# A change to a kernel

A Trainium2 kernel in raw Bass. Each change is traced through the code before it is run; then its result is given, and at the end why.

## The inputs

From the reference program:

~~~python
kernel_name = 'mk_conv_seq_d4_conv_nchw512_24daa1'
~~~

The reference program's inputs, by name, type and shape:

~~~text
x: float32 [2, 512, 32, 32]
L0_conv_bn1_g: float32 [512]
L0_conv_bn1_b: float32 [512]
L0_conv_bn2_g: float32 [512]
L0_conv_bn2_b: float32 [512]
L0_conv_qw: float32 [8, 64, 64]
L0_conv_kw: float32 [8, 64, 64]
L0_conv_vw: float32 [8, 64, 64]
L0_conv_out_w: float32 [512, 512]
L0_conv_out_b: float32 [512]
L0_conv_off_dw_w: float32 [64, 1, 6, 6]
L0_conv_off_dw_b: float32 [64]
L0_conv_off_pw_w: float32 [2, 64]
L0_conv_cpb_w1: float32 [2, 128]
L0_conv_cpb_b1: float32 [128]
L0_conv_cpb_w2: float32 [128, 128]
L0_conv_cpb_b2: float32 [128]
L0_conv_cpb_w3: float32 [128, 1]
L0_conv_cpb_b3: float32 [1]
L0_conv_mlp_w1: float32 [2048, 512]
L0_conv_mlp_b1: float32 [2048]
L0_conv_mlp_w2: float32 [512, 2048]
L0_conv_mlp_b2: float32 [512]
L1_conv_dw_w: float32 [256, 1, 3, 3]
L1_conv_dw_b: float32 [256]
L1_conv_pw_w: float32 [512, 256, 1, 1]
L1_conv_pw_b: float32 [512]
L1_conv_off_w: float32 [18, 512, 3, 3]
L1_conv_off_b: float32 [18]
L1_conv_dc_w: float32 [512, 512, 3, 3]
L1_conv_dc_b: float32 [512]
L1_conv_ln_g: float32 [512]
L1_conv_ln_b: float32 [512]
L1_conv_a_dw_w: float32 [256, 1, 3, 3]
L1_conv_a_dw_b: float32 [256]
L1_conv_a_pw_w: float32 [512, 256, 1, 1]
L1_conv_a_pw_b: float32 [512]
L2_conv_wq: float32 [64, 512]
L2_conv_bq: float32 [64]
L2_conv_wk: float32 [64, 512]
L2_conv_bk: float32 [64]
L2_conv_wv: float32 [512, 512]
L2_conv_bv: float32 [512]
L2_conv_gamma: float32 [1]
L3_conv_gn_scale: float32 [512]
L3_conv_gn_bias: float32 [512]
L3_conv_W_qkv: float32 [512, 1536]
L3_conv_b_qkv: float32 [1536]
L3_conv_W_out: float32 [512, 512]
L3_conv_b_out: float32 [512]
~~~

## The kernel

This version passes the check below. Parts that the changes do not touch are left out, as marked.

~~~python
from contextlib import ExitStack
import math
import numpy as np
import concourse.bass as bass
from concourse import mybir
F32 = mybir.dt.float32
F32R = mybir.dt.float32r
BF16 = mybir.dt.bfloat16
I32 = mybir.dt.int32
U32 = mybir.dt.uint32
ALU = mybir.AluOpType
ACT = mybir.ActivationFunctionType
AX = mybir.AxisListType
P = 128
B, C, H, W = 2, 512, 32, 32
HW = H * W
TOK = B * HW
CT = C // P
NF = 512
NT = TOK // NF
GROUPS, DH = 8, 64
PAIRS = CT * B
NJ = 64
HID = 4 * C
class Scope:
    used = []
    def __init__(self, nc, stack, tag):
        self.nc, self.stack, self.tag = nc, stack, tag
    def sb(self, name, shape, dt=F32, side=None):
        return self.stack.enter_context(self.nc.sbuf_tensor(f"{self.tag}_{name}", shape, dt, side=side))
    def ps(self, name, shape):
        return self.stack.enter_context(self.nc.psum_tensor(f"{self.tag}_{name}", shape, F32))
    def sem(self, name):
        sem = self.stack.enter_context(self.nc.semaphore(f"{self.tag}_{name}"))
        self.used.append(sem)
        return sem
    def block(self):
        return self.stack.enter_context(self.nc.Block())
def clear_semaphores(nc):
    with nc.Block() as block:
        @block.gpsimd
        def _(pool):
            for sem in Scope.used:
                pool.sem_clear(sem)
    Scope.used.clear()
def layer0_sampling(nc, d, g):
    with ExitStack() as stack:
        s = Scope(nc, stack, "smp")
        Q, KBD, VBD, POS, PX, W1P = g["Q"], g["KBD"], g["VBD"], g["POS"], g["POSX"], g["W1P"]
        vec, ident = g["vec"], g["ident"]
        V = g["V"]
        XN = g["X"]
        QW = s.sb("qw", [P, CT, P])
        KW = s.sb("kw", [P, CT, P])
        VW = s.sb("vw", [P, CT, DH])
        PR = H + 4
        QP = s.sb("qpad", [P, PAIRS * PR + 4, W + 2])
        s1 = s.sb("s1", [P, CT])
        OFF = s.sb("off", [P, PAIRS * 9, 8])
        PWB = s.sb("pwb", [P, 2, 2, P])
        GP = s.sb("gpix", [P, 2, PAIRS * 2 * NJ])
        TH = GP[:].rearrange("p a (r h j) -> p a r h j", r=PAIRS, h=2)
        VG = s.sb("vgrid", [P, 2, PAIRS * 2 * NJ])
        OFG = VG[:, 0, 0:PAIRS * NJ]
# ... lines 65 to 77 stand in the diff
                                                        s.sem("pwb_ready"), s.sem("off_mm"), s.sem("tanh_done"))
        grid, hx_a, hx_ready, hy_a, hy_ready, sm_ready = (s.sem("grid"), s.sem("hx_a"), s.sem("hx_ready"),
                                                          s.sem("hy_a"), s.sem("hy_ready"), s.sem("sm_ready"))
        xt_mm, xt_ready = s.sem("xt_mm"), s.sem("xt_ready")
        kv_mm, kv_ready, k_mm, kbd_ready, v_mm, vbd_ready = (s.sem("kv_mm"), s.sem("kv_ready"), s.sem("k_mm"),
                                                             s.sem("kbd_ready"), s.sem("v_mm"), s.sem("vbd_ready"))
        qflat = QP[:].rearrange("p h w -> p (h w)")
        U = [qflat[:, i * P * 32:(i + 1) * P * 32].rearrange("p (g q) -> p g q", q=32) for i in range(2)]
        NTM = qflat[:, 2 * P * 32:2 * P * 32 + P * 8].rearrange("p (g e) -> p g e", e=8)
        REST = qflat[:, 2 * P * 32 + P * 8:2 * P * 32 + P * 13].rearrange("p (k m) -> p k m", m=P)
        NTB, W1R, W1S = REST[:, 0, :], REST[:, 1:3, :], REST[:, 3:5, :]
        UB = s.sb("ub", [P, P, 32], BF16)
        W1F = s.sb("w1f", [P, P])
        W1B = s.sb("w1b", [P, 3, P], BF16)
        pos_step, pos_abs, pos_ln, pos_sgn, w1_step = (s.sem("pos_step"), s.sem("pos_abs"), s.sem("pos_ln"),
                                                       s.sem("pos_sgn"), s.sem("w1_step"))
        block = s.block()
        NQ = CT * NT
        @block.sync
# ... lines 97 to 129 stand in the diff
                    i = t * NT + n
                    if i >= 4:
                        pe.wait_ge(q_ready, i - 3)
# ... lines 133 to 138 stand in the diff
                if i >= 2:
                    pe.wait_ge(xt_ready, i - 1)
                for k in range(4):
                    col = b * HW + (half * 4 + k) * P
                    mm = pe.transpose(pt[:, i % 2, k, :], XN[:, t, col:col + P], ident[:])
                mm.then_inc(xt_mm, 1)
            pe.wait_ge(gelu_done, 1)
            pe.wait_ge(pwb_ready, 4)
            pe.wait_ge(q_ready, NQ)
            for xy in range(2):
                for gh in range(2):
# ... lines 150 to 165 stand in the diff
            mm.then_inc(k_mm, 1)
            for pr in range(PAIRS):
                for gh in range(2):
                    r = slice(gh * DH, gh * DH + DH)
                    mm = pe.matmul(pt[r, pr % 2, pr // 2, 0:DH] if gh == 0 else pq[r, pr % 2, pr // 2 * DH:pr // 2 * DH + DH],
                                   KV[r, pr, :], VW[r, pr // B, :], start=True, stop=True)
# ... lines 172 to 177 stand in the diff
                act.copy(Q[:, t, n * NF:(n + 1) * NF], pq[:, i % 4, :]).then_inc(q_ready, 1)
            for i in range(PAIRS * 2):
# ... lines 180 to 186 stand in the diff
            for xy in range(2):
                for gh in range(2):
                    act.wait_ge(off_mm, xy * 2 + gh + 1)
                    act.activation(TH[:, xy, :, gh, :], pq[:, xy * 2 + gh, :].rearrange("p (a j) -> p a j", j=NJ),
                                   ACT.Tanh).then_inc(tanh_done, 1)
            act.wait_ge(grid, 7)
            act.activation(HX[:], GP[:, 0, :], ACT.Abs, bias=V("neg_px")).then_inc(hx_a, 1)
# ... lines 194 to 200 stand in the diff
                    act.activation(U[1], U[1], ACT.Ln, bias=1.0).then_inc(pos_ln, 1)
                    act.activation(U[0], U[0], ACT.Sign).then_inc(pos_sgn, 1)
                if c >= 2:
                    act.wait_ge(sm_ready, c - 1)
                act.activation(HYA[:, c % 2, :], GP[:, 1, :], ACT.Abs, bias=V("neg_py", c)).then_inc(hy_a, 1)
                act.wait_ge(hy_a, c + 1)
                act.activation(HYA[:, c % 2, :], HYA[:, c % 2, :], ACT.Relu, bias=1.0, scale=-1.0
                               ).then_inc(hy_ready, 1)
        @block.vector
        def _(v):
# ... lines 211 to 236 stand in the diff
                    else:
# ... lines 238 to 244 stand in the diff
                src = src[:, :] if part == 0 else src
                v.tensor_copy(W1B[:, part, :], src).then_inc(w1_step, 1)
                n += 1
                v.wait_ge(w1_step, n)
                if part < 2:
                    v.tensor_tensor(W1R[:, part, :], src, W1B[:, part, :], ALU.subtract).then_inc(w1_step, 1)
                    n += 1
                    v.wait_ge(w1_step, n)
            v.tensor_scalar(W1S[:, 0, :], W1B[:, 0, :], V("w_part", 0), None, ALU.mult).then_inc(w1_step, 1)
            n += 1
            for part in (1, 2):
                v.wait_ge(w1_step, n)
                v.scalar_tensor_tensor(W1S[:, part % 2, :], W1B[:, part, :], V("w_part", part), W1S[:, 1 - part % 2, :],
# ... lines 258 to 263 left out
            jg = vec[:, V.at["j_grid"]:V.at["j_grid"] + 2 * NJ].rearrange("p (a j) -> p a j", a=2)
            for xy in range(2):
                th = TH[:, xy].rearrange("p a g j -> p (a g) j")
                v.scalar_tensor_tensor(VG[:, xy, :].rearrange("p (a j) -> p a j", j=NJ), th, 4.0,
                                       jg[:, xy, :].unsqueeze(1).broadcast_to([P, 2 * PAIRS, NJ]),
# ... lines 269 to 281 left out
                                   ).then_inc(pos_step, 1)
            v.wait_ge(pos_step, 2)
            v.tensor_tensor(NTM, VG[:, 0, :].rearrange("p (g e) -> p g e", e=8),
                            vec[:, V.at["j_mask"]:V.at["j_mask"] + 8].unsqueeze(1).broadcast_to([P, P, 8]),
                            ALU.mult).then_inc(pos_step, 1)
            v.wait_ge(pos_step, 3)
            v.tensor_reduce(NTB, NTM, AX.X, ALU.add).then_inc(pos_step, 1)
            v.wait_ge(pos_step, 4)
# ... lines 290 to 295 stand in the diff
            n = 6
            for part in range(3):
# ... lines 298 to 303 stand in the diff
                else:
                    v.scalar_tensor_tensor(POS[:], UB[:], V("u_part", part), POS[:], ALU.mult, ALU.add).then_inc(pos_step, 1)
                n += 1
                if part < 2:
                    v.tensor_tensor(U[0], U[0], UB[:], ALU.subtract).then_inc(pos_step, 1)
                    n += 1
            v.wait_ge(pos_step, n)
            v.tensor_scalar(PX[:], POS[:], V("axis_mask", 0), None, ALU.mult).then_inc(pos_step, 1)
            v.wait_ge(pos_step, n + 1)
            v.tensor_scalar(POS[:], POS[:], V("axis_mask", 1), None, ALU.mult).then_inc(pos_step, 1)
            v.wait_ge(kv_mm, 1)
            v.tensor_copy(KV, pk[:]).then_inc(kv_ready, 1)
            v.wait_ge(k_mm, 1)
            for gh in range(2):
                r = slice(gh * DH, gh * DH + DH)
                v.tensor_scalar(KBD[r, :, gh * NJ:(gh + 1) * NJ], po[r, :].rearrange("p (a j) -> p a j", j=NJ),
                                DH ** -0.5, None, ALU.mult).then_inc(kbd_ready, 1)
            v.wait_ge(v_mm, 1)
            for gh in range(2):
                r = slice(gh * DH, gh * DH + DH)
                for par in range(2):
                    src = pt[r, par, :, 0:DH] if gh == 0 else pq[r, par, 0:4 * DH].rearrange("p (a o) -> p a o", o=DH)
                    v.tensor_copy(VBD[r, par:PAIRS:2, gh * DH:(gh + 1) * DH], src).then_inc(vbd_ready, 1)
def layer0_bias(nc, d, g):
    with ExitStack() as stack:
        s = Scope(nc, stack, "cpb")
        POS, POSX, W1P, V = g["POS"], g["POSX"], g["W1P"], g["V"]
        KPI = 16
        ITERS = GROUPS * B * NJ // KPI
# ... lines 333 to 345 left out
        w_in, split, win_zero, win_ready = s.sem("w_in"), s.sem("split"), s.sem("win_zero"), s.sem("win_ready")
# ... lines 347 to 362 left out
        def quad_of(quad):
            c, half = divmod(quad, 2)
            return half, c // 2, c % 2, c
        def spread(eng, group, slot):
            eng.tensor_tensor(EXP[:, slot].rearrange("p (y x) -> p y x", x=W),
                              POSX[:, group, :].broadcast_to([P, H, W]),
                              POS[:, group, :].rearrange("p o y -> p y o").broadcast_to([P, H, W]),
# ... lines 370 to 372 left out
        def _(sp):
# ... lines 374 to 378 left out
            sp.dma_start(W2F[:], d["cpb_w2"]).then_inc(w_in, 16)
# ... lines 380 to 384 left out
            store(slice(ITERS, ITERS + 1))
# ... lines 386 to 388 left out
        def _(pool):
            for slot in range(2):
                spread(pool, slice(slot, slot + 1), slot)
# ... lines 392 to 402 left out
        def _(pe):
            def layer1(quad):
                half, slot, j, _ = quad_of(quad)
                for r in range(4):
                    rows = slice(32 * r, 32 * r + 32)
                    mm = pe.matmul(z1[:, r, :], W1P[rows, j, :], EXP[rows, slot, half * NF:(half + 1) * NF],
# ... lines 409 to 486 left out
        def _(v):
# ... lines 488 to 495 left out
            v.wait_ge(w_in, 16)
# ... lines 497 to 518 left out
def layer0_attention(nc, d, g):
    with ExitStack() as stack:
        s = Scope(nc, stack, "att")
        Q, KBD, VBD, AO, ident = g["Q"], g["KBD"], g["VBD"], g["AO"], g["ident"]
        NC = HW // P
        qf, af = Q[:].rearrange("p t n -> p (t n)"), AO[:].rearrange("p t n -> p (t n)")
        BS = s.sb("bs", [P, 3, HW])
        E = s.sb("e", [P, 3, NC * 2, NJ])
# ... lines 527 to 538 left out
        def _(sp):
            for a in range(PAIRS):
# ... lines 541 to 546 left out
            for u in range(3):
                sp.wait_ge(bias_in[u], 16 * len(range(u, PAIRS, 3)))
        @block.tensor
        def _(pe):
            def products(a):
# ... lines 552 to 554 left out
                for c in range(NC):
                    pe.matmul(ps[:, a % 2, c, :], qf[:, a * HW + c * P:a * HW + (c + 1) * P], KBD[:, a, :],
                              start=True, stop=False)
                    mm = pe.matmul(ps[:, a % 2, c, :], BS[:, a % 3, c * P:(c + 1) * P], ident[:], start=False, stop=True)
                mm.then_inc(sim_mm, 1)
            def turn(a):
# ... lines 561 to 563 left out
                for c in range(NC):
                    mm = pe.transpose(pa[:, c, :], E[:, a % 3, 2 * c:2 * c + 2, :].rearrange("p h j -> p (h j)"), ident[:])
                    if c % 4 == 3:
                        mm.then_inc(at_mm, 1)
            def values(a):
                for n in range(2):
# ... lines 570 to 572 left out
                    pe.matmul(pv[:, n, :], VBD[:, a, :], AT[:, a % 2, n * NF:(n + 1) * NF], start=True, stop=True
# ... lines 574 to 576 left out
            for a in range(PAIRS):
                if a + 2 < PAIRS:
# ... lines 579 to 582 left out
            values(PAIRS - 1)
        @block.vector
        def _(v):
            def shift(a):
                u = a % 2
                sim = ps[:, u].rearrange("p c (h j) -> p (c h) j", j=NJ)
# ... lines 589 to 593 left out
                v.tensor_tensor(E[:, a % 3], sim, MX[:, u, :].unsqueeze(2).broadcast_to([P, NC * 2, NJ]), ALU.subtract
                                ).then_inc(shifted, 1)
            def divide(a):
# ... lines 597 to 602 left out
                v.tensor_tensor(E[:, a % 3], E[:, a % 3], SU[:, u, :].unsqueeze(2).broadcast_to([P, NC * 2, NJ]), ALU.mult
# ... lines 604 to 606 left out
            for a in range(PAIRS):
                divide(a)
                if a + 2 < PAIRS:
                    shift(a + 2)
        @block.scalar
        def _(act):
# ... lines 613 to 620 left out
            for a in range(PAIRS):
                if a + 1 < PAIRS:
# ... lines 623 to 631 left out
            outputs(PAIRS - 1)
def layer0_mlp(nc, d, g):
    with ExitStack() as stack:
        s = Scope(nc, stack, "mlp")
        X, AO, WO, W1, W2, V = g["X"], g["AO"], g["WO"], g["W1"], g["W2"], g["V"]
# ... lines 637 to 645 left out
        py = s.ps("py", [P, CT, NF])
# ... lines 647 to 665 left out
        def _(pe):
            def three(out, i, cols, xa, xb, first, last):
# ... lines 668 to 670 left out
                return pe.matmul(out, a, xb, start=False, stop=last)
# ... lines 672 to 674 left out
            with pe.Fori(0, NT) as n:
# ... lines 676 to 678 left out
                def second(m):
# ... lines 680 to 683 left out
                    for o in range(CT):
                        if m == 0:
                            pe.wait_ge(y_ready, n * CT + o + 1)
                        mm = three(py[:, o, :], i, slice(o * P, (o + 1) * P), HA[:, m % 2, :], HB[:, m % 2, :],
                                   m == 0, m == HT - 1)
                    mm.then_inc(h_free, 1)
                for m in range(CT):
                    pe.wait_ge(hid_ready, n * HT + m + 1)
                    for k in range(CT):
# ... lines 693 to 696 left out
                        mm = three(ph[:, m, :], k, slice(m * P, (m + 1) * P), AA[:, k, :], AB[:, k, :], k == 0, k == CT - 1)
                    mm.then_inc(proj_mm, 1)
                for m in range(HT):
# ... lines 700 to 705 left out
                    for k in range(CT):
# ... lines 707 to 709 left out
                        mm = three(ph[:, m % 4, :], i, slice(k * P, (k + 1) * P), XA[:, k, :], XB[:, k, :],
# ... lines 711 to 716 left out
        def _(act):
            act.sem_inc(hid_ready, 4)
            with act.Fori(0, NT) as n:
# ... lines 720 to 753 left out
        def _(pool):
            with pool.Fori(0, NT) as n:
# ... lines 756 to 759 left out
        def _(v):
# ... lines 761 to 764 left out
            with v.Fori(0, NT) as n:
# ... lines 766 to 796 left out
def layer1(nc, d, g):
    with ExitStack() as stack:
        s = Scope(nc, stack, "dc")
        X, GATE, V, ident, WX = g["X"], g["GATE"], g["V"], g["ident"], g["X_AS_WEIGHTS"]
        HP = H + 4
        TAPS, K2 = 9, 2
        CHUNKS = HW // P
        S = NT * TAPS * 4
        SLOTS, GR, YR = 3, 4, 4
        def early(*tiles):
            with ExitStack() as room:
                t = Scope(nc, room, "dc")
                return [t.sb(*tile) for tile in tiles]
        PW, junk = early(("pw", [P, K2, C]), ("junk", [P, HW]))
        DH = s.sb("dh", [P, CT, TOK], F32R)
# ... lines 812 to 816 left out
        XP, OFW, DG, APW = early(("xp", [P, K2 * B, H + 2, W + 2]), ("ofw", [P, CT, TAPS, 32]), ("dg", [P, TAPS, P]),
# ... lines 818 to 823 left out
        ST = s.sb("st", [P, CT, NT, 6])
# ... lines 825 to 827 left out
        OT = s.sb("ot", [P, NT, 18, 4])
        A = {n: s.sb(n, [P, S]) for n in ("py", "px", "fy", "fx", "gy", "gx")}
# ... lines 830 to 835 left out
        LM, LR, LN = (s.sb("lm", [P, NT, 4, 2]), s.sb("lr", [P, NT, 4]), s.sb("ln", [P, NT, 4]))
        py = s.ps("py4", [P, CT, NF])
        pn = s.ps("pn", [P, CT, NF])
        po, pg, pt = pn[:, 0, :], pn[:, 1, :], pn[:, 2, :]
        x_spill = nc.dram_tensor("x_spill", (P, CT * TOK), F32).ap()
        table = [[nc.dram_tensor(f"conv_out{u}{b}", (HP * HP, C), F32).ap() for b in range(B)] for u in range(SLOTS)]
# ... lines 842 to 845 left out
        in_a, w_in, grid_in, dcb_in = s.sem("in_a"), s.sem("w_in"), s.sem("grid_in"), s.sem("dcb_in")
        spilled, wr_in = s.sem("spilled"), s.sem("wr_in")
        zeroed, xp_ready, dw_step = s.sem("zeroed"), s.sem("xp_ready"), s.sem("dw_step")
        edged, dg_ready, dw_mm, dw_ready, one_ready = (s.sem("edged"), s.sem("dg_ready"), s.sem("dw_mm"), s.sem("dw_ready"),
# ... lines 850 to 862 left out
        part, sampled = s.sem("part"), s.sem("sampled")
# ... lines 864 to 869 left out
        LAST = [(PLACE[TAPS - 1, n // 2]) * CHUNKS + (n % 2) * 4 + 4 for n in range(NT)]
# ... lines 871 to 873 left out
        def _(sp):
# ... lines 875 to 885 left out
            sp.wait_ge(zeroed, 3)
            for k in range(CT):
                sp.dma_start(OFW[:, k, :, 0:18], d["off_wT"].rearrange("t (k p) o -> k p t o", p=P)[k]).then_inc(w_in, 16)
            edge = 2 * HP + 2
            gaps = H - 1
            for u in range(SLOTS):
                for b in range(B):
                    rows = table[u][b]
                    sp.dma_start(rows[0:edge, :], ZERO[0:edge, :]).then_inc(borders, 16)
                    sp.dma_start(rows[HP * HP - edge:, :], ZERO[0:edge, :]).then_inc(borders, 16)
                    middle = rows[edge + W:edge + W + gaps * HP, :].rearrange("(y x) c -> y x c", x=HP)[:, 0:4, :]
                    sp.dma_start(middle, ZERO[0:gaps, :].unsqueeze(1).broadcast_to([gaps, 4, C])).then_inc(borders, 16)
            weights(1)
            for i, (tap, b) in enumerate(ORDER):
# ... lines 900 to 902 left out
                for c in range(CHUNKS):
                    j = i * CHUNKS + c
                    sp.wait_ge(ys_ready, j + 1)
                    for y in range(4):
                        sp.dma_start(pixels[2 + c * 4 + y, 2:2 + W, :], YS[y * W:(y + 1) * W, j % YR, :]).then_inc(stored[j % YR], 16)
# ... lines 908 to 915 left out
        def _(pool):
            pool.memset(XP[:, :, 0:H + 2:H + 1, :], 0.0).then_inc(edged, 1)
            pool.memset(XP[:, :, 1:H + 1, 0:W + 2:W + 1], 0.0).then_inc(edged, 1)
            pool.memset(DP[:], 0.0).then_inc(zeroed, 1)
            pool.memset(OFW[:], 0.0).then_inc(zeroed, 1)
            pool.memset(ZERO[:], 0.0).then_inc(zeroed, 1)
# ... lines 922 to 948 left out
        def _(pe):
            pe.wait_ge(xp_ready, B * K2)
            pe.wait_ge(edged, 2)
            pe.wait_ge(dg_ready, TAPS)
            for half in range(2):
                for tap in range(TAPS):
                    ky, kx = divmod(tap, 3)
                    mm = pe.matmul(pn[:, half, :], DG[:, tap, :], XP[:, B * K2 - 1, ky + 16 * half:ky + 16 * half + 16, kx:kx + W],
# ... lines 957 to 959 left out
            for n in range(NT):
# ... lines 961 to 970 left out
            pe.wait_ge(w_in, 16 * CT)
            pe.wait_ge(d_ready, CT * B)
            for k in range(CT):
                for tap in range(TAPS):
                    ky, kx = divmod(tap, 3)
                    for n in range(NT):
                        b, half = divmod(n, 2)
                        mm = pe.matmul(po[32 * n:32 * n + 32, :], OFW[:, k, tap, :],
                                       DP[:, k, b, 1 + ky + 16 * half:17 + ky + 16 * half, 1 + kx:1 + kx + W],
# ... lines 980 to 982 left out
            for q in range(4):
                mm = pe.transpose(pt[:, q * P:(q + 1) * P], OF[:, q * P:(q + 1) * P], ident[:])
# ... lines 985 to 993 left out
            for i, (tap, b) in enumerate(ORDER):
                pe.wait_ge(wh_ready, tap + 1)
                pe.wait_ge(wl_ready, tap + 1)
                for c in range(CHUNKS):
                    j = i * CHUNKS + c
                    pixels = slice(b * HW + c * P, b * HW + (c + 1) * P)
# ... lines 1000 to 1007 left out
            for n in range(NT):
                for q in range(4):
                    pe.wait_ge(normed, n * 4 + q + 1)
                    for m in range(CT):
                        if q == 0 and n:
                            pe.wait_ge(sig, (n - 1) * CT + m + 1)
                        mm = pe.transpose(pn[:, m, q * P:(q + 1) * P], ACC[:, n * 4 + q, m * P:(m + 1) * P], ident[:])
                mm.then_inc(n_mm, 1)
                cols = slice(n * NF, (n + 1) * NF)
# ... lines 1017 to 1025 left out
        def _(act):
            for b, t in HALVES:
                act.copy(XP[:, t * B + b, 1:H + 1, 1:W + 1], X[:, t, b * HW:(b + 1) * HW].rearrange("p (h w) -> p h w", h=H)
                         ).then_inc(xp_ready, 1)
            for tap in range(TAPS):
                act.activation(DG[:, tap, :], ident[:], ACT.Copy, scale=V("dw_w", TAPS + tap)).then_inc(dg_ready, 1)
            act.copy(ONE[:], ident[:]).then_inc(one_ready, 1)
            for k in range(K2):
                for b in range(B):
                    act.activation(junk[:], X[:, K2 + k, b * HW:(b + 1) * HW], ACT.Copy, scale=1.0 / HW,
# ... lines 1036 to 1041 left out
            act.wait_ge(zeroed, 1)
# ... lines 1043 to 1050 left out
            for n in range(NT):
                b, half = divmod(n, 2)
                for m in range(CT):
                    act.wait_ge(pw_mm, n * CT + m + 1)
                    act.activation(DP[:, m, b, 2 + 16 * half:18 + 16 * half, 2:2 + W],
                                   py[:, m, :].rearrange("p (h w) -> p h w", w=W), ACT.Identity, bias=V("pw_b", m)
# ... lines 1057 to 1060 left out
            for b in range(B):
                for m in range(CT):
                    act.wait_ge(d_ready, b * CT + m + 1)
                    act.copy(DH[:, m, b * HW:(b + 1) * HW].rearrange("p (h w) -> p h w", h=H),
                             DP[:, m, b, 2:2 + H, 2:2 + W]).then_inc(dh_ready, 1)
# ... lines 1066 to 1069 left out
            act.activation(OF[:], po, ACT.Identity, bias=V("off_b")).then_inc(of_ready, 1)
# ... lines 1071 to 1075 left out
            def moments(n, q):
                i = n * 4 + q
                act.wait_ge(sampled, LAST[n] - 3 + q)
                act.activation(LJ[:], ACC[:, i, :], ACT.Copy, scale=-1.0 / C, accum_out=LM[:, n, q, 0:1]).then_inc(l_mean, 1)
# ... lines 1080 to 1083 left out
            def deviations(n):
                act.activation(LR[:, n, :], LM[:, n, :, 1], ACT.Sqrt, scale=1.0 / C, bias=V("eps5")).then_inc(l_std, 1)
                act.wait_ge(l_shift, n + 1)
                for q in range(4):
                    act.activation(ACC[:, n * 4 + q, :], ACC[:, n * 4 + q, :], ACT.Identity, scale=LR[:, n, q:q + 1],
                                   bias=LN[:, n, q:q + 1]).then_inc(normed, 1)
            def gates(n):
                act.wait_ge(n_mm, n + 1)
                for m in range(CT):
# ... lines 1093 to 1096 left out
                    act.activation(OUT[:, m, :], pn[:, m, :], ACT.Sigmoid, bias=V("ln_b", m), scale=V("ln_g", m)
# ... lines 1098 to 1110 left out
            for n in range(NT):
                for q in range(4) if n < NT - 1 else range(2, 4):
                    moments(n, q)
                deviations(n)
                if n == NT - 2:
                    moments(NT - 1, 0)
                    moments(NT - 1, 1)
                gates(n)
        @block.vector
        def _(v):
            v.wait_ge(edged, 2)
            for i, (b, t) in enumerate(HALVES[:-1]):
                v.wait_ge(xp_ready, i + 1)
                o = DW[:, t, b * HW:(b + 1) * HW].rearrange("p (h w) -> p h w", h=H)
                for tap in range(TAPS):
                    ky, kx = divmod(tap, 3)
                    src = XP[:, t * B + b, ky:ky + H, kx:kx + W]
# ... lines 1128 to 1132 left out
            for b in range(B):
                for half in range(2):
                    for m in range(CT):
                        v.wait_ge(d_raw, (b * 2 + half) * CT + m + 1)
                        v.bn_stats(ST[:, m, b * 2 + half, :], DP[:, m, b, 2 + 16 * half:18 + 16 * half, 2:2 + W]
# ... lines 1138 to 1144 left out
                for m in range(CT):
                    o = DP[:, m, b, 2:2 + H, 2:2 + W]
# ... lines 1147 to 1171 left out
            for name in "yx":
                v.tensor_scalar(A["p" + name][:], A["p" + name][:], -2.0, float(H), ALU.max, ALU.min).then_inc(at, 1)
# ... lines 1174 to 1217 left out
            def sample(u, tap, b, c):
# ... lines 1219 to 1222 left out
                for k in range(4):
                    if k:
                        v.wait_ge(part, u * 3 + k)
                    v.scalar_tensor_tensor(o, G[:, u % GR, k // 2, (k % 2) * C:(k % 2 + 1) * C], WT[:, k, col:col + 1],
                                           DCB[:] if tap == 0 and k == 0 else o, ALU.mult, ALU.add
                                           ).then_inc(part if k < 3 else sampled, 1)
# ... lines 1229 to 1270 left out
def layer2(nc, d, g):
    with ExitStack() as stack:
        s = Scope(nc, stack, "lin")
        X, V, ident = g["X"], g["V"], g["ident"]
        D, NC = DH, HW // P
# ... lines 1276 to 1295 left out
        w_in, one, q_mm, q_raw, k_mm, k_raw = (s.sem("w_in"), s.sem("one"), s.sem("q_mm"), s.sem("q_raw"),
                                               s.sem("k_mm"), s.sem("k_raw"))
        q_low, q_high, q_exp, q_ready = s.sem("q_low"), s.sem("q_high"), s.sem("q_exp"), s.sem("q_ready")
# ... lines 1299 to 1306 left out
        def _(sp):
            sp.dma_start(WQ[:], d["wqT"].rearrange("(k p) o -> p k o", p=P)).then_inc(w_in, 16)
            sp.dma_start(WK[:], d["wkT"].rearrange("(k p) o -> p k o", p=P)).then_inc(w_in, 16)
            sp.dma_start(WV[:], d["wvT"].rearrange("(k p) o -> p k o", p=P)).then_inc(w_in, 16)
            sp.dma_start(BK[:], d["bk_rows"]).then_inc(w_in, 16)
            sp.dma_start(BV[:], d["bv_rows"]).then_inc(w_in, 16)
            g["prefetch"](sp)
            sp.wait_ge(w_in, 80)
            g["prefetch_done"](sp)
        @block.tensor
        def _(pe):
            def queries(n):
                if n:
                    pe.wait_ge(q_raw, n)
                for k in range(CT):
                    mm = pe.matmul(pq[:], WQ[:, k, :], X[:, k, n * NF:(n + 1) * NF], start=(k == 0), stop=(k == CT - 1))
                mm.then_inc(q_mm, 1)
# ... lines 1324 to 1361 left out
            def outputs(b):
                pe.wait_ge(ksb_ready, b + 1)
                for n in range(2 * b, 2 * b + 2):
                    pe.wait_ge(q_ready, n + 1)
# ... lines 1366 to 1377 left out
            pe.wait_ge(w_in, 80)
# ... lines 1379 to 1397 left out
        def _(act):
            def keys(b):
                act.wait_ge(k_low, b + 1)
                act.activation(KM[:, b], KM[:, b], ACT.Exp, scale=PARAM).then_inc(k_exp, 1)
# ... lines 1402 to 1404 left out
            def query_exp(n):
                act.wait_ge(q_low, n + 1)
                act.activation(QM[:, n, :], QM[:, n, :], ACT.Exp, scale=PARAM).then_inc(q_exp, 1)
            act.wait_ge(w_in, 80)
# ... lines 1409 to 1423 left out
        def _(v):
            def outputs(b):
                for n in range(2 * b, 2 * b + 2):
# ... lines 1427 to 1429 left out
                    v.wait_ge(q_ready, n + 1)
# ... lines 1431 to 1437 left out
            v.wait_ge(w_in, 80)
            for b in range(B):
# ... lines 1440 to 1465 left out
                for n in range(2 * b, 2 * b + 2):
                    v.wait_ge(q_high, n + 1)
                    v.wait_ge(q_exp, n + 1)
                    v.tensor_tensor(QR[:, n, :], QR[:, n, :], QM[:, n, :], ALU.add).then_inc(q_ready, 1)
            outputs(B - 1)
def layer3_front(nc, d, g):
    with ExitStack() as stack:
        s = Scope(nc, stack, "gn")
        X, V = g["X"], g["V"]
        qk_parts, v_heads = g["qk_parts"], g["v_heads"]
        NC, HEADS, RING = HW // P, C // DH, 4
# ... lines 1477 to 1495 left out
        def _(sp):
# ... lines 1497 to 1513 left out
            for r in range(RING):
                sp.wait_ge(v_out[r], 16 * CHUNKS // RING)
                sp.wait_ge(part_out[r], 32 * NT * PER + 16)
# ... lines 1517 to 1541 left out
        def _(act):
# ... lines 1543 to 1545 left out
            for b in range(B):
                for m in range(2, CT):
                    act.activation(HN[:, m, b * HW:(b + 1) * HW], X[:, m, b * HW:(b + 1) * HW], ACT.Identity,
                                   bias=SH[:, m, b:b + 1], scale=RS[:, m, b:b + 1]).then_inc(hn_a, 1)
# ... lines 1550 to 1555 left out
        def _(v):
# ... lines 1557 to 1559 left out
            v.wait_ge(stats, CT * NT)
# ... lines 1561 to 1596 left out
def layer3_attention(nc, d, g):
    with ExitStack() as stack:
        s = Scope(nc, stack, "sa")
        AO, ident = g["AO"], g["ident"]
        qk_parts, v_heads = g["qk_parts"], g["v_heads"]
        af = AO[:].rearrange("p t n -> p (t n)")
        NC = HW // P
# ... lines 1604 to 1616 left out
        MM = s.sb("mm", [P, 2, UNITS], F32R)
# ... lines 1618 to 1622 left out
        po = s.ps("po", [P, 2, NF])
        pt, psm = s.ps("pt", [2 * UNITS, NF]), s.ps("psm", [P, NF])
        ones_set, rows_set, zeroed = s.sem("ones_set"), s.sem("rows_set"), s.sem("zeroed")
# ... lines 1626 to 1648 left out
        def _(sp):
            def load(pair):
                t, b = divmod(pair, B)
                j = pair % SLOTS
                q = [qk_parts[t, b, part].rearrange("(u e) n -> e u n", e=DH) for part in range(2)]
                k = [qk_parts[CT + t, b, part].rearrange("(u e) n -> e u n", e=DH) for part in range(2)]
                sp.dma_start(QA[0:DH, j].bitcast(F32), q[0]).then_inc(loaded[j], 16)
                sp.dma_start(KA[0:DH, j].bitcast(F32), k[0]).then_inc(loaded[j], 16)
                sp.dma_start(QA[DH:P, j].bitcast(F32), q[1]).then_inc(loaded[j], 16)
                sp.dma_start(KA[DH:P, j].bitcast(F32), k[0]).then_inc(loaded[j], 16)
                sp.dma_start(KB[0:DH, j].bitcast(F32), k[1]).then_inc(loaded[j], 16)
                sp.dma_start(QB[0:DH, j].bitcast(F32), q[0]).then_inc(loaded[j], 16)
                if pair >= SLOTS:
                    sp.dma_start(QB[DH:DH + 2, j].bitcast(F32), ZERO[:].unsqueeze(1).broadcast_to([2, 2, HW])
                                 ).then_inc(loaded[j], 16)
# ... lines 1664 to 1667 left out
            def maxima(pair):
                sp.wait_ge(mt_done, pair + 1)
                for u in range(2):
                    for part in range(2):
                        row, src = DH + part, (part * 2 + u) * NC
# ... lines 1673 to 1679 left out
            sp.wait_ge(zeroed, SLOTS + 1)
# ... lines 1681 to 1693 left out
        def _(pool):
            for j in range(SLOTS):
                pool.memset(KB[DH:DH + 2, j].rearrange("p u n -> p (u n)").bitcast(F32), -1.0).then_inc(rows_set, 1)
                pool.memset(QB[DH:DH + 2, j].rearrange("p u n -> p (u n)").bitcast(F32), 0.0).then_inc(zeroed, 1)
            pool.wait_ge(rows_set, SLOTS)
            pool.wait_ge(zeroed, SLOTS)
            pool.memset(ZERO[:], 0.0).then_inc(zeroed, 1)
            pool.wait_ge(zeroed, SLOTS + 1)
# ... lines 1702 to 1716 left out
        def _(pe):
# ... lines 1718 to 1727 left out
            def turn_maxima(pair):
# ... lines 1729 to 1731 left out
                pe.transpose(pt[:, 0:P], MM[:].rearrange("p a j -> p (a j)").bitcast(F32), ident[:]).then_inc(m_mm, 1)
# ... lines 1733 to 1750 left out
            def sums(pair, half):
# ... lines 1752 to 1760 left out
            pe.wait_ge(zeroed, SLOTS)
# ... lines 1762 to 1793 left out
        def _(act):
# ... lines 1795 to 1800 left out
            for pair in range(GS):
                for c in range(STEPS):
                    half, k = divmod(c, NC)
                    h = pair * 2 + half
                    for u in range(2):
# ... lines 1806 to 1808 left out
                        act.activation(ET[:, k, u, :], pb[:, u, :], ACT.Exp, scale=DH ** -0.5).then_inc(exp_done, 1)
# ... lines 1810 to 1812 left out
        def _(v):
# ... lines 1814 to 1841 left out
            def scale(pair, half):
# ... lines 1843 to 1846 left out
                v.tensor_tensor(af[:, at:at + NF], po[:, half, :], RC[:], ALU.mult).then_inc(out_ready, 1)
# ... lines 1848 to 1867 left out
def layer3_project(nc, d, g, out):
    with ExitStack() as stack:
        s = Scope(nc, stack, "op")
        X, AO, V = g["X"], g["AO"], g["V"]
        WO = g["W_OUT"]
        py = s.ps("py", [P, 2 * CT, NF])
        y_mm, x_ready, stored = s.sem("y_mm"), s.sem("x_ready"), s.sem("stored")
        x_in = s.sem("x_in")
# ... lines 1876 to 1878 left out
        def _(sp):
            sp.dma_start(X[:].rearrange("p t n -> p (t n)"), g["x_dram"]).then_inc(x_in, 16)
# ... lines 1881 to 1886 left out
            sp.wait_ge(stored, 16 * NT * CT)
# ... lines 1888 to 1899 left out
        def _(v):
            v.wait_ge(x_in, 16)
# ... lines 1902 to 1931 left out
    group, half, axis, term = p // 32, (p // 16) % 2, (p // 8) % 2, p % 8
# ... lines 1933 to 1951 left out
    n, tap, q = (a.reshape(1, -1) for a in np.meshgrid(np.arange(NT), np.arange(9), np.arange(4), indexing="ij"))
# ... lines 1953 to 1995 left out
        g["ident"] = s.sb("ident", [P, P])
# ... lines 1997 to 2004 left out
            g["Q"] = a.sb("q", [P, CT, TOK])
            attention = ExitStack()
            k = Scope(nc, attention, "l0k")
            g["KBD"], g["VBD"] = k.sb("kbd", [P, PAIRS, P], side="right"), k.sb("vbd", [P, PAIRS, P], side="right")
# ... lines 2009 to 2073 left out
~~~

## The check

Each version is built for the chip and then run in the instruction-level simulator with its race detector on. The run must end, and the outputs must be finite and agree with the reference within bounds. A version can fail by a data race, a semaphore race, a deadlock, NaN or inf, wrong values, a read of memory that it has not written, or a refusal by the build. The simulator fills memory that was never written with NaN and refuses most reads of bytes that still belong to an earlier tile. The race detector takes semaphore waits and drains, with what follows from them, as order. Queue order serves between TensorE's matmuls and transposes, except in the row-tile case below; on another engine it does not order a compute instruction's write after an earlier compute instruction's read, whatever the distance. It also counts as data races, when nothing orders them, two engines on one PSUM bank and 32-partition quadrant, reads included; two matmuls from different row tiles of one tiling mode into one bank and quadrant; and two Pool instructions in which different Q7 cores both read or both write the same 16 partitions, the cores being counted from each operand's start partition. A wait on an engine's compute instruction covers its earlier compute instructions. Most reads of SBUF or PSUM bytes last written under another tensor's name are refused, padding included.

## Change 1, to the kernel above

~~~diff
--- before.py
+++ after.py
@@ -65,13 +65,19 @@
         XNT = s.sb("xnt", [P, PAIRS, HW // P, P])
         KV = OFF[:].rearrange("p a x -> p (a x)")[:, 0:PAIRS * NJ].rearrange("p (a j) -> p a j", j=NJ)
         HX = s.sb("hx", [P, 2 * PAIRS * NJ])
+        ON_PE = 16
+        with ExitStack() as room:
+            DG = Scope(nc, room, "smp").sb("dg", [P, ON_PE, P])
         HYA = s.sb("hya", [P, 2, 2 * PAIRS * NJ])
         SM = XN[:].rearrange("p t n -> p (t n)").rearrange("p (c k) -> p c k", c=HW // P)
         pq = s.ps("pq", [P, 4, NF])
         pt = s.ps("pt", [P, 2, 4, P])
         pk = s.ps("pk", [P, PAIRS, NJ])
         po = s.ps("po", [P, NF])
-        x_in, small_in, w_in = s.sem("x_in"), s.sem("small_in"), s.sem("w_in")
+        x_in = [s.sem(f"x_in{t}") for t in range(CT)]
+        small_in, qw_in, w_in = s.sem("small_in"), s.sem("qw_in"), s.sem("w_in")
+        dg_ready, taps_mm = s.sem("dg_ready"), s.sem("taps_mm")
+        edged = s.sem("edged")
         zeroed, s1_ready, xn_ready = s.sem("zeroed"), s.sem("s1_ready"), s.sem("xn_ready")
         q_mm, q_ready, qp_ready = s.sem("q_mm"), s.sem("q_ready"), s.sem("qp_ready")
         tap, gelu_done, pwb_ready, off_mm, tanh_done = (s.sem("tap"), s.sem("gelu_done"),
@@ -97,33 +103,40 @@
         def _(sp):
             sp.dma_start(vec[:], d["vec"]).then_inc(small_in, 16)
             sp.dma_start(ident[:], d["ident"]).then_inc(small_in, 16)
-            for t in range(CT):
+            def load(t):
                 sp.dma_start(XN[:, t, :].rearrange("p (b n) -> p b n", b=B),
-                             d["x"].rearrange("b (t p) h w -> t p b (h w)", p=P)[t]).then_inc(x_in, 16)
+                             d["x"].rearrange("b (t p) h w -> t p b (h w)", p=P)[t]).then_inc(x_in[t], 16)
+            load(0)
             sp.wait_ge(zeroed, 1)
             for gh in range(2):
                 rows = slice(gh * DH, gh * DH + DH)
-                for tile, name in ((QW, "qwT"), (KW, "kwT")):
-                    sp.dma_start(tile[rows, :, gh * DH:gh * DH + DH],
-                                 d[name].rearrange("(t a) c o -> a c t o", a=2)[gh]).then_inc(w_in, 16)
+                sp.dma_start(QW[rows, :, gh * DH:gh * DH + DH],
+                             d["qwT"].rearrange("(t a) c o -> a c t o", a=2)[gh]).then_inc(qw_in, 16)
+            for t in range(1, CT):
+                load(t)
+            sp.wait_ge(zeroed, 2)
+            for gh in range(2):
+                rows = slice(gh * DH, gh * DH + DH)
+                sp.dma_start(KW[rows, :, gh * DH:gh * DH + DH],
+                             d["kwT"].rearrange("(t a) c o -> a c t o", a=2)[gh]).then_inc(w_in, 16)
                 sp.dma_start(VW[rows, :, :],
                              d["vwT"].rearrange("(t a) c o -> a c t o", a=2)[gh]).then_inc(w_in, 16)
             sp.dma_start(W1F[:], d["w1rows"]).then_inc(w_in, 16)
         @block.gpsimd
         def _(pool):
-            pool.memset(QW[:], 0.0)
+            pool.memset(QW[:], 0.0).then_inc(zeroed, 1)
             pool.memset(KW[:], 0.0).then_inc(zeroed, 1)
-            pool.memset(QP[:], 0.0).then_inc(zeroed, 1)
+            pool.memset(QP[:, :, 0:W + 2:W + 1], 0.0).then_inc(edged, 1)
+            pool.memset(QP[:, 0:1, 1:W + 1], 0.0).then_inc(edged, 1)
+            last = H + 1 + (PAIRS - 1) * PR
+            pool.memset(QP[:, H + 1:last, :].rearrange("p (r q) w -> p r q w", q=PR)[:, :, 0:4, 1:W + 1], 0.0).then_inc(edged, 1)
+            pool.memset(QP[:, last:, 1:W + 1], 0.0).then_inc(edged, 1)
+            pool.memset(PWB[:], 0.0).then_inc(zeroed, 1)
             pool.memset(KBD[:], 0.0)
-            pool.memset(VBD[:], 0.0)
-            pool.memset(PWB[:], 0.0).then_inc(zeroed, 1)
-            pool.wait_ge(hx_ready, 1)
-            for c in range(HW // P):
-                pool.wait_ge(hy_ready, c + 1)
-                pool.tensor_tensor(SM[:, c, :], HX[:], HYA[:, c % 2, :], ALU.mult).then_inc(sm_ready, 1)
+            pool.memset(VBD[:], 0.0).then_inc(zeroed, 1)
         @block.tensor
         def _(pe):
-            pe.wait_ge(w_in, 7 * 16)
+            pe.wait_ge(qw_in, 2 * 16)
             for t in range(CT):
                 pe.wait_ge(xn_ready, t + 1)
                 for n in range(NT):
@@ -133,6 +146,14 @@
                     pe.matmul(pq[:, i % 4, :], QW[:, t, :], XN[:, t, n * NF:(n + 1) * NF],
                               start=True, stop=True).then_inc(q_mm, 1)
             pe.wait_ge(small_in, 32)
+            pe.wait_ge(dg_ready, ON_PE)
+            pe.wait_ge(edged, 4)
+            pe.wait_ge(qp_ready, NQ)
+            for k in range(ON_PE):
+                dy, dx = divmod(36 - ON_PE + k, 6)
+                images = QP[:, 0:PAIRS * PR, dx:dx + 29:4].rearrange("p (r q) x -> p r q x", q=PR)[:, :, dy:dy + 29:4, :]
+                mm = pe.matmul(po[:], DG[:, k, :], images, start=(k == 0), stop=(k == ON_PE - 1))
+            mm.then_inc(taps_mm, 1)
             for i in range(PAIRS * 2):
                 pr, half = divmod(i, 2)
                 t, b = divmod(pr, B)
@@ -150,16 +171,17 @@
                     pe.matmul(pq[:, xy * 2 + gh, :], PWB[:, xy, gh, :], OFG,
                               start=True, stop=True).then_inc(off_mm, 1)
             pe.wait_ge(xt_ready, PAIRS * 2)
-            pe.wait_ge(sm_ready, HW // P)
-            for pr in range(PAIRS):
-                for gh in range(2):
-                    for c in range(HW // P):
+            for c in range(HW // P):
+                pe.wait_ge(sm_ready, c + 1)
+                for pr in range(PAIRS):
+                    for gh in range(2):
                         mm = pe.matmul(pk[gh * DH:(gh + 1) * DH, pr, :],
                                        XNT[:, pr, c, gh * DH:(gh + 1) * DH],
                                        SM[:, c, (pr * 2 + gh) * NJ:(pr * 2 + gh + 1) * NJ],
-                                       start=(c == 0), stop=(c == HW // P - 1))
+                                       start=(c == 0 and pr == 0), stop=(c == HW // P - 1 and pr == PAIRS - 1))
             mm.then_inc(kv_mm, 1)
             pe.wait_ge(kv_ready, 1)
+            pe.wait_ge(w_in, 5 * 16)
             for t in range(CT):
                 mm = pe.matmul(po[:, t * B * NJ:(t + 1) * B * NJ], KW[:, t, :],
                                KV[:, t * B:(t + 1) * B, :], start=True, stop=True)
@@ -172,6 +194,9 @@
             mm.then_inc(v_mm, 1)
         @block.scalar
         def _(act):
+            act.wait_ge(small_in, 32)
+            for k in range(ON_PE):
+                act.activation(DG[:, k, :], ident[:], ACT.Copy, scale=V("off_dw_w", 36 - ON_PE + k)).then_inc(dg_ready, 1)
             for i in range(NQ):
                 act.wait_ge(q_mm, i + 1)
                 t, n = divmod(i, NT)
@@ -180,7 +205,7 @@
                 pr, half = divmod(i, 2)
                 act.wait_ge(xt_mm, i + 1)
                 act.copy(XNT[:, pr, half * 4:half * 4 + 4, :], pt[:, i % 2, :, :]).then_inc(xt_ready, 1)
-            act.wait_ge(tap, 36)
+            act.wait_ge(tap, 36 - ON_PE + 1)
             act.activation(OFG.rearrange("p (a j) -> p a j", j=NJ),
                            OFF[:].rearrange("p (a y) x -> p a (y x)", y=9)[:, :, 0:NJ], ACT.Gelu,
                            bias=V("off_dw_b")).then_inc(gelu_done, 1)
@@ -194,7 +219,7 @@
             act.wait_ge(hx_a, 1)
             act.activation(HX[:], HX[:], ACT.Relu, bias=1.0, scale=-1.0).then_inc(hx_ready, 1)
             for c in range(HW // P):
-                if c == 1:
+                if c == 2:
                     act.wait_ge(pos_step, 5)
                     act.activation(U[1], U[0], ACT.Abs).then_inc(pos_abs, 1)
                     act.wait_ge(pos_abs, 1)
@@ -211,26 +236,37 @@
             v.wait_ge(small_in, 32)
             v.tensor_scalar(s1[:], V("bn1_g", 0, CT), 1.0 / math.sqrt(1.0 + 1e-5), None, ALU.mult).then_inc(s1_ready, 1)
             v.wait_ge(s1_ready, 1)
-            v.wait_ge(x_in, CT * 16)
-            for t in range(CT):
+            def normalise(t):
+                v.wait_ge(x_in[t], 16)
                 v.tensor_scalar(XN[:, t, :], XN[:, t, :], s1[:, t:t + 1], V("bn1_b", t), ALU.mult, ALU.add
                                 ).then_inc(xn_ready, 1)
+            def queries(t):
+                for n in range(NT):
+                    b, half = divmod(n, 2)
+                    row = (t * B + b) * PR + 1 + half * (NF // W)
+                    v.wait_ge(q_ready, t * NT + n + 1)
+                    v.tensor_copy(QP[:, row:row + NF // W, 1:W + 1],
+                                  Q[:, t, n * NF:(n + 1) * NF].rearrange("p (h w) -> p h w", w=W)).then_inc(qp_ready, 1)
+            normalise(0)
+            normalise(1)
             v.wait_ge(zeroed, 3)
             for xy in range(2):
                 for gh in range(2):
                     r = slice(gh * DH, gh * DH + DH)
                     v.tensor_copy(PWB[r, xy, gh, :], V("off_pw_w", xy)[r].broadcast_to([DH, P])).then_inc(pwb_ready, 1)
-            for i in range(NQ):
-                t, n = divmod(i, NT)
-                b, half = divmod(n, 2)
-                row = (t * B + b) * PR + 1 + half * (NF // W)
-                v.wait_ge(q_ready, i + 1)
-                v.tensor_copy(QP[:, row:row + NF // W, 1:W + 1], Q[:, t, n * NF:(n + 1) * NF].rearrange("p (h w) -> p h w", w=W)
-                              ).then_inc(qp_ready, 1)
+            queries(0)
+            normalise(2)
+            queries(1)
+            normalise(3)
+            queries(2)
+            queries(3)
             v.wait_ge(qp_ready, NQ)
+            v.wait_ge(edged, 4)
             n = 0
             for dy in range(6):
                 for dx in range(6):
+                    if n == 36 - ON_PE:
+                        break
                     src = QP[:, dy:dy + PAIRS * PR - 3:4, dx:dx + 29:4]
                     if n == 0:
                         v.tensor_scalar(OFF[:], src, V("off_dw_w", 0), None, ALU.mult).then_inc(tap, 1)
@@ -238,7 +274,11 @@
                         v.wait_ge(tap, n)
                         v.scalar_tensor_tensor(OFF[:], src, V("off_dw_w", n), OFF[:], ALU.mult, ALU.add).then_inc(tap, 1)
                     n += 1
-            v.wait_ge(w_in, 7 * 16)
+            v.wait_ge(taps_mm, 1)
+            v.wait_ge(tap, n)
+            sums = OFF[:].rearrange("p (a y) x -> p a (y x)", y=9)[:, :, 0:NJ]
+            v.tensor_tensor(sums, sums, po[:].rearrange("p (a j) -> p a j", j=NJ), ALU.add).then_inc(tap, 1)
+            v.wait_ge(w_in, 5 * 16)
             n = 0
             for part in range(3):
                 src = W1F if part == 0 else W1R[:, part - 1]
@@ -290,6 +330,12 @@
             gq = vec[:, V.at["grid_q"]:V.at["grid_q"] + 32]
             v.tensor_tensor(U[0], gq.unsqueeze(1).broadcast_to([P, P, 32]),
                             NTB.unsqueeze(2).broadcast_to([P, P, 32]), ALU.subtract).then_inc(pos_step, 1)
+            def hats(*chunks):
+                v.wait_ge(hx_ready, 1)
+                for c in chunks:
+                    v.wait_ge(hy_ready, c + 1)
+                    v.tensor_tensor(SM[:, c, :], HX[:], HYA[:, c % 2, :], ALU.mult).then_inc(sm_ready, 1)
+            hats(0, 1)
             v.wait_ge(pos_ln, 1)
             v.wait_ge(pos_sgn, 1)
             v.tensor_tensor(U[0], U[0], U[1], ALU.mult).then_inc(pos_step, 1)
@@ -298,6 +344,7 @@
                 v.wait_ge(pos_step, n)
                 v.tensor_copy(UB[:], U[0]).then_inc(pos_step, 1)
                 n += 1
+                hats(2 * part + 2, 2 * part + 3)
                 v.wait_ge(pos_step, n)
                 if part == 0:
                     v.tensor_scalar(POS[:], UB[:], V("u_part", 0), V("u_one"), ALU.mult, ALU.add).then_inc(pos_step, 1)
~~~

### Trace

1. The diff, hunk by hunk.
- Allocation: `DG` [P,16,128] in a closed room, so `HYA` takes its bytes. `x_in` becomes four semaphores; `qw_in`, `dg_ready`, `taps_mm`, `edged` are new.
- sync: loads reordered, QW on `qw_in`, KW/VW/W1F on `w_in`, waits on `zeroed` 1 and 2.
- Pool: QW and KW memsets each increment `zeroed`; the full QP memset becomes four border memsets on `edged`; PWB now precedes KBD and VBD; the SM products go.
- PE: waits on `qw_in`; 16 tap matmuls into `po`; the `pk` loop has c outermost with new start/stop; later `w_in` wait of 80.
- ACT: fills DG; waits `tap` 21; the position step moves to c == 2.
- Vector: `normalise`/`queries` interleaved; 20 taps, then an add from `po`; `hats` writes SM.

2. DG over HYA. DG is 16*128*4 = 8192 bytes per partition, HYA 2*1024*4 = 8192, so there is no growth. Can ACT write HYA while PE still reads DG? ACT passes `act.wait_ge(tap, 36 - ON_PE + 1)` first. Tap 21 is the vector add after `v.wait_ge(taps_mm, 1)`. Each HYA half is written in full before it is read under that name. Closed.

3. Loads. `x_in[t]` receives 16 from one DMA and `normalise(t)` waits 16. `qw_in` receives two DMAs, 32, and PE waits 32. `w_in` receives KW 2, VW 2, W1F 1, so 80, and both waiters use `5 * 16`. QW DMAs follow `zeroed` 1 (the QW memset), KW DMAs follow `zeroed` 2. Counts agree.

4. QP coverage, now that it is not cleared whole. It has 8*36+4 = 292 rows of 34. Columns 0 and 33 are set on all rows. Row 0 is set. `last` = 33+252 = 285; rows 33:285 split into 7 groups of 36, first four rows each: 33..36, 69..72, up to 249..252. Rows 285..291 are set. Data rows are 36r+1..36r+32 from `queries`: r=0 gives 1..32, r=7 gives 253..284. Every byte is covered, with no border write on a data byte. Readers wait `edged` 4 and `qp_ready` 16. Closed.

5. Tap matmuls. k=0 is tap 20, (dy,dx) = (3,2); k=15 is tap 35, (5,5). `images` is 8 pairs by 8 rows by 8 columns = 512; rows dy..dy+28 reach 33 < 36. Output is one fp32 bank, start at k=0, stop at k=15. Vector taps: at n = 20 the inner loop breaks, and at dy = 4 and 5 it breaks at once, so n stays 20 and `tap` is 20. The add waits 20 and `taps_mm`, takes one PSUM input and one SBUF input, and makes `tap` 21. `sums` picks 64 of each 72, in the same (pair, y, x) order as `po`. Values agree.

6. PSUM group in `pk`: 8*64*4 = 2048 bytes, one bank. With c outermost, would a later start clear other groups? `start=(c == 0 and pr == 0)` fires once per gh; gh 0 writes partitions 0-63 and gh 1 64-127, separate quadrants. The Trainium skill states that `first_mm` clears the bank in the quadrants written, and later matmuls overwrite where bits are clear. For pr = 1..7 at c = 0 the columns are clear and overwritten; at c = 1..7 they accumulate. Correct. The next `po` use, by KW, waits `kv_ready`, after the vector's read of `po`. Closed.

7. Is there a cycle through `hats`? Vector issues the U[0] subtract (`pos_step` 5), then `hats(0, 1)` needs `hy_ready` 2. ACT does c=0 and c=1 without `pos_step` or `sm_ready`. At c=2 ACT waits `pos_step` 5, already issued, makes `pos_ln`/`pos_sgn`, then `sm_ready` 1, met by hat 0. Then hats 2,3; 4,5; 6,7 follow, each freeing a HYA slot through `sm_ready` c-1. Last: c=7 needs `sm_ready` 6, hat 5 done. PE waits `sm_ready` c+1. No cycle. SM aliases XN; the hats wait `hx_ready`, which ACT raises after all its `xt_mm` waits, so XN's readers are done.

8. Early pipeline. PE t=0 needs `xn_ready` 1; `queries(0)` needs `q_ready` 4, which needs t=0 alone; `normalise(2)` then frees t=2. ACT fills DG first, after `small_in` 32, and depends on nothing else. PE's wait for `qp_ready` 16 comes after all query matmuls. No stall.

9. Pool order and `zeroed`. The sequence is QW (1), KW (2), four border memsets on `edged`, PWB (3), KBD (no increment), VBD (4). Before, the order was KBD, VBD, then PWB with `zeroed` 3, so `v.wait_ge(zeroed, 3)` covered KBD and VBD too. Now that wait covers only work up to PWB. Who waits for `zeroed` 4?

10. The printed waits on `zeroed` are sync at 1, sync at 2 and vector at 3. A left-out line that the diff does not alter cannot wait for 4, because the earlier version raised `zeroed` only three times and would have hung. The `edged` 4 waits cover memsets in front of PWB. The SM products that let Pool signal later, through `sm_ready`, have left Pool. So no increment at or after KBD's memset is waited on in this block.

11. The other side: after `v.wait_ge(k_mm, 1)` vector writes `KBD[r, :, gh * NJ:(gh + 1) * NJ]`, and after `v_mm` it writes `VBD[r, par:PAIRS:2, ...]`. Does `k_mm` carry order from Pool? It hangs on PE, which waits `kv_ready`, `w_in` (sync, `zeroed` 2), `sm_ready` (vector), `xt_ready` (ACT). None passes through KBD's or VBD's memset. `pool.memset(KBD[:], 0.0)` covers those same bytes on all partitions, so two writes on different engines are unordered. That Pool would in practice finish long before is time, not order; the detector counts only waits and drains, with what follows from them. The Trainium skill describes engines as independent streams synchronised only by semaphores.

12. Weighing. Space, counts, PSUM flags, aliases and the hat ring close. The certain fault on every schedule is the unordered pair on KBD, and after it on VBD: Pool's memset against vector's block write. Values would probably be right in simulated time, so the race detector is the first to object. The forecast is a data race at the vector's first KBD write.

Verdict before the run: it fails with a data race (chance of passing: 6 in 100).

### Result

The version failed with a data race.

~~~text
RaceCondition: Single-core race (core 0)
WRITE(l0k_kbd) without proper synchronization with prior op WRITE(l0k_kbd) which is Pool instruction #12, but this WRITE is only synchronized with Pool instructions through #11.
Prior Instruction I-76 :  PL Memset out=[dt.float32@l0k_kbd_set:[[1024, 128], [1, 1024]]] mode=Const constant=0 
Current Instruction I-687 : DVE TensorScalarPtr wait:S[smp_k_mm]>=1 out=[dt.float32@l0k_kbd_set:[[1024, 64], [128, 8], [1, 64]]] in=[dt.float32@smp_po_set:[[512, 64], [1, 512]], 0.125] op0=AluOpType.mult reverse0=False op1=AluOpType.bypass reverse1=False apply_transpose=False is_tensor_scalar_addr=False is_scalar_tensor_tensor=False is_tensor_tensor_scan=False negate_second_output=False  update:S[smp_kbd_ready]++1
~~~

## Trying a fix

Steps 9 to 12 found this fault. Prior I-76, Pool instruction #12, is the `KBD` memset; current I-687 is vector's `KBD` write behind `k_mm`, covered only through #11, the `PWB` memset. The repair must order both `KBD` and `VBD` memsets before vector's writes. Waiting for `zeroed` 4 does so and keeps the new Pool order.

~~~diff
--- before.py
+++ after.py
@@ -361,4 +361,5 @@
             v.wait_ge(kv_mm, 1)
             v.tensor_copy(KV, pk[:]).then_inc(kv_ready, 1)
+            v.wait_ge(zeroed, 4)
             v.wait_ge(k_mm, 1)
             for gh in range(2):
~~~

Increment 4 of `zeroed` hangs on the `VBD` memset, and a wait on it covers the earlier `KBD` memset, so all `KBD` and `VBD` block writes are ordered. Pool has four increments and no wait in this block, so no cycle appears. The remaining risk is a fault after I-687 that the first stop hid; the `v_mm` products reuse `pt` and `pq` only after ACT's reads, through `xt_ready` and `sm_ready`. A pass is likely. Chance of passing: 90 in 100.

The patched version passed the check.

The run confirms that waiting for `zeroed` 4 orders both clears before vector's block writes; the patched version was not run on a chip. It cures the fault and keeps the new Pool order and all overlap in the code except that vector's `KBD` writes now also wait for the `VBD` clear. The forecast's "Pool has four increments" is true of `zeroed` alone: four more go to `edged`. Raising vector's earlier wait on `zeroed` from 3 to 4 would order the same writes, but it would hold vector's `PWB` copies for both clears as well.

## Why change 1 failed

The rule comes from the check and the message: only semaphore waits and drains, with what follows from them, order two engines. Before the change the `PWB` memset came last of Pool's memsets, so `v.wait_ge(zeroed, 3)` covered both clears as well. The Trainium skill's architecture page also calls unsynchronised access to one memory a real hazard. A memset landing late would zero the block, but Pool's memsets wait for nothing and the vector write comes far later, so harm on a chip is unsettled and not run.

The trace in hindsight. Steps 9 to 11 decided it, and they hold. Step 10 reasoned about left-out waits soundly, since the earlier Pool code raised `zeroed` only three times. The second fault, on `VBD`, has the same form; no run of the failing version shows it, and the patched version's wait for 4 covers it. The passing run also bears out in the simulator the closures of steps 2 to 8, among them the shared bytes of `DG` and `HYA`, the QP borders, the `pk` flags and the `hats` ring.

To carry over. When instructions on one queue are reordered, recount which of them each existing semaphore value still covers, and check every later reader or writer of their bytes on another engine against the ones that moved behind the waited increment.
